# Phase-0 expert output added to the residual by accumulating gathers, with the tile-done counting of the first FFN re-based

A Trainium2 kernel in raw Bass, reviewed for correctness before it was run.

## The reference

~~~python
import numpy as np
import jax
import jax.numpy as jnp
def _softmax(x, axis=-1):
    return jax.nn.softmax(x, axis=axis)
def _gelu(x):
    return jax.nn.gelu(x, approximate=True)
def _silu(x):
    return jax.nn.silu(x)
def _sigmoid(x):
    return jax.nn.sigmoid(x)
def _layernorm(x, axis=-1, eps=1e-05):
    m = jnp.mean(x, axis=axis, keepdims=True)
    v = jnp.var(x, axis=axis, keepdims=True)
    return (x - m) / jnp.sqrt(v + eps)
def _scatter_add(tgt, idx, src, axis=0):
    return tgt.at[idx].add(src)
def _segment_sum(src, seg, n):
    return jax.ops.segment_sum(src, seg, n)
kernel_name = 'mk_macaron_d2_jaxref_r8_038523'
def setup_inputs(seed: int=0):
    np.random.seed(seed)
    _w = jnp.asarray
    def _L0_attn_setup():
        import jax, jax.numpy as jnp
        import numpy as np
        HEADS = 16
        key = jax.random.key(seed)
        k1, k2, k3 = jax.random.split(key, 3)
        b, n, c = (4, 512, 128)
        x = jax.random.normal(k1, (b, n, c), dtype=jnp.float32)
        qkv_w = jax.random.normal(k2, (c, c), dtype=jnp.float32) * c ** (-0.5)
        temp = jnp.ones((HEADS, 1), dtype=jnp.float32)
        out_w = jax.random.normal(k3, (c, c), dtype=jnp.float32) * c ** (-0.5)
        out_b = jnp.zeros((c,), dtype=jnp.float32)
        return {'x': x, 'qkv_w': qkv_w, 'temp': temp, 'out_w': out_w, 'out_b': out_b}
    _L0_attn_in = _L0_attn_setup()
    def _L0_ffn_setup():
        import jax, jax.numpy as jnp
        import numpy as np
        D_MODEL = 128
        D_FF = 512
        N_EXPERTS = 4
        key = jax.random.key(seed)
        ks = jax.random.split(key, 8)
        s_in = 1.0 / np.sqrt(D_MODEL)
        s_ff = 1.0 / np.sqrt(D_FF)
        x = jax.random.normal(ks[0], (4, 256, D_MODEL), dtype=jnp.float32)
        W1 = jax.random.uniform(ks[1], (N_EXPERTS, D_MODEL, D_FF), jnp.float32, -s_in, s_in)
        b1 = jax.random.uniform(ks[2], (N_EXPERTS, D_FF), jnp.float32, -s_in, s_in)
        W2 = jax.random.uniform(ks[3], (N_EXPERTS, D_FF, D_MODEL), jnp.float32, -s_ff, s_ff)
        b2 = jax.random.uniform(ks[4], (N_EXPERTS, D_MODEL), jnp.float32, -s_ff, s_ff)
        Wg = jax.random.uniform(ks[5], (D_MODEL, N_EXPERTS), jnp.float32, -s_in, s_in)
        bg = jax.random.uniform(ks[6], (N_EXPERTS,), jnp.float32, -s_in, s_in)
        return {'x': x, 'W1': W1, 'b1': b1, 'W2': W2, 'b2': b2, 'Wg': Wg, 'bg': bg}
    _L0_ffn_in = _L0_ffn_setup()
    def _L1_attn_setup():
        import jax, jax.numpy as jnp
        import numpy as np
        NUM_HEADS = 16
        ROPE_BASE = 10000.0
        ROPE_SCALE = 3.0
        def _rope_tables(L, head_dim, dtype):
            theta = 1.0 / ROPE_BASE ** (jnp.arange(0, head_dim, 2, dtype=jnp.float32) / head_dim) * ROPE_SCALE
            ang = jnp.arange(L, dtype=jnp.float32)[:, None] * theta[None, :]
            return (jnp.cos(ang).astype(dtype), jnp.sin(ang).astype(dtype))
        def _apply_rope(t, cos, sin):
            B, H, L, D = t.shape
            tr = t.reshape(B, H, L, D // 2, 2)
            real, imag = (tr[..., 0], tr[..., 1])
            c = cos[None, None, :, :]
            s = sin[None, None, :, :]
            out_real = real * c - imag * s
            out_imag = real * s + imag * c
            return jnp.stack([out_real, out_imag], axis=-1).reshape(B, H, L, D)
        key = jax.random.key(seed)
        k1, k2, k3 = jax.random.split(key, 3)
        B, L, C = (4, 256, 128)
        std = 1.0 / np.sqrt(C)
        x = jax.random.normal(k1, (B, L, C), dtype=jnp.float32)
        w_qkv = jax.random.normal(k2, (C, 3 * C), dtype=jnp.float32) * std
        w_proj = jax.random.normal(k3, (C, C), dtype=jnp.float32) * std
        b_proj = jnp.zeros((C,), dtype=jnp.float32)
        return {'x': x, 'w_qkv': w_qkv, 'w_proj': w_proj, 'b_proj': b_proj}
    _L1_attn_in = _L1_attn_setup()
    def _L1_ffn_setup():
        import jax, jax.numpy as jnp
        import numpy as np
        DMODEL = 128
        N_EXPERTS = 32
        EXPERT_SIZE = 64
        N_HEADS = 4
        WEIGHT_SCALE = 1.0
        key = jax.random.key(seed)
        k0, k1, k2, k3 = jax.random.split(key, 4)
        x = jax.random.normal(k0, (2, 256, DMODEL), dtype=jnp.float32)
        expert_sel = jax.random.normal(k1, (N_EXPERTS, DMODEL), dtype=jnp.float32) * DMODEL ** (-0.5)
        keys = jax.random.normal(k2, (N_EXPERTS, DMODEL, EXPERT_SIZE), dtype=jnp.float32) * DMODEL ** (-0.5)
        values = jax.random.normal(k3, (N_EXPERTS, EXPERT_SIZE, DMODEL), dtype=jnp.float32) * (N_EXPERTS * EXPERT_SIZE) ** (-0.5)
        return {'x': x, 'expert_sel': expert_sel, 'keys': keys, 'values': values}
    _L1_ffn_in = _L1_ffn_setup()
    _d = {'L0_attn_x': _L0_attn_in['x'], 'L0_attn_qkv_w': _L0_attn_in['qkv_w'], 'L0_attn_temp': _L0_attn_in['temp'], 'L0_attn_out_w': _L0_attn_in['out_w'], 'L0_attn_out_b': _L0_attn_in['out_b'], 'L0_ffn_W1': _L0_ffn_in['W1'], 'L0_ffn_b1': _L0_ffn_in['b1'], 'L0_ffn_W2': _L0_ffn_in['W2'], 'L0_ffn_b2': _L0_ffn_in['b2'], 'L0_ffn_Wg': _L0_ffn_in['Wg'], 'L0_ffn_bg': _L0_ffn_in['bg'], 'L1_attn_w_qkv': _L1_attn_in['w_qkv'], 'L1_attn_w_proj': _L1_attn_in['w_proj'], 'L1_attn_b_proj': _L1_attn_in['b_proj'], 'L1_ffn_expert_sel': _L1_ffn_in['expert_sel'], 'L1_ffn_keys': _L1_ffn_in['keys'], 'L1_ffn_values': _L1_ffn_in['values']}
    _x0 = _d['L0_attn_x']
    _d['L0_attn_x'] = jax.random.normal(jax.random.fold_in(jax.random.key(seed), 1), (16, 512, 128), dtype=_x0.dtype)
    del _x0
    return _d
def reference(L0_attn_x, L0_attn_qkv_w, L0_attn_temp, L0_attn_out_w, L0_attn_out_b, L0_ffn_W1, L0_ffn_b1, L0_ffn_W2, L0_ffn_b2, L0_ffn_Wg, L0_ffn_bg, L1_attn_w_qkv, L1_attn_w_proj, L1_attn_b_proj, L1_ffn_expert_sel, L1_ffn_keys, L1_ffn_values):
    def _L0_attn_ref(x, qkv_w, temp, out_w, out_b):
        import jax, jax.numpy as jnp
        import numpy as np
        HEADS = 16
        b, n, c = x.shape
        h = HEADS
        d = c // h
        w = jnp.einsum('bnc,oc->bno', x, qkv_w).reshape(b, n, h, d).transpose(0, 2, 1, 3)
        norm = jnp.sqrt(jnp.sum(w * w, axis=-2, keepdims=True))
        w_normed = w / jnp.maximum(norm, 1e-12)
        s = jnp.sum(w_normed * w_normed, axis=-1) * temp[None, :, :]
        pi = jax.nn.softmax(s, axis=1)
        pi_norm = pi / (jnp.sum(pi, axis=-1, keepdims=True) + 1e-08)
        dots = jnp.einsum('bhn,bhnd->bhd', pi_norm, w * w)
        attn = 1.0 / (1.0 + dots)
        out = -w * pi[..., None] * attn[:, :, None, :]
        out = out.transpose(0, 2, 1, 3).reshape(b, n, c)
        return jnp.einsum('bnc,oc->bno', out, out_w) + out_b
    def _L0_ffn_ref(x, W1, b1, W2, b2, Wg, bg):
        import jax, jax.numpy as jnp
        import numpy as np
        D_MODEL = 128
        D_FF = 512
        N_EXPERTS = 4
        gate_logits = jnp.einsum('bld,de->ble', x, Wg) + bg
        idx = jnp.argmax(jax.nn.softmax(gate_logits, axis=-1), axis=-1)
        h = jnp.einsum('bld,edf->belf', x, W1) + b1[None, :, None, :]
        h = jax.nn.gelu(h, approximate=False)
        y = jnp.einsum('belf,efd->beld', h, W2) + b2[None, :, None, :]
        onehot = jax.nn.one_hot(idx, N_EXPERTS, dtype=x.dtype)
        out = jnp.einsum('beld,ble->bld', y, onehot)
        return out
    def _L1_attn_ref(x, w_qkv, w_proj, b_proj):
        import jax, jax.numpy as jnp
        import numpy as np
        NUM_HEADS = 16
        ROPE_BASE = 10000.0
        ROPE_SCALE = 3.0
        def _rope_tables(L, head_dim, dtype):
            theta = 1.0 / ROPE_BASE ** (jnp.arange(0, head_dim, 2, dtype=jnp.float32) / head_dim) * ROPE_SCALE
            ang = jnp.arange(L, dtype=jnp.float32)[:, None] * theta[None, :]
            return (jnp.cos(ang).astype(dtype), jnp.sin(ang).astype(dtype))
        def _apply_rope(t, cos, sin):
            B, H, L, D = t.shape
            tr = t.reshape(B, H, L, D // 2, 2)
            real, imag = (tr[..., 0], tr[..., 1])
            c = cos[None, None, :, :]
            s = sin[None, None, :, :]
            out_real = real * c - imag * s
            out_imag = real * s + imag * c
            return jnp.stack([out_real, out_imag], axis=-1).reshape(B, H, L, D)
        B, L, C = x.shape
        H = NUM_HEADS
        D = C // H
        scale = D ** (-0.5)
        qkv = (x @ w_qkv).reshape(B, L, 3, H, D).transpose(2, 0, 3, 1, 4)
        q, k, v = (qkv[0], qkv[1], qkv[2])
        cos, sin = _rope_tables(L, D, x.dtype)
        q = _apply_rope(q, cos, sin)
        k = _apply_rope(k, cos, sin)
        attn = jnp.einsum('bhqd,bhkd->bhqk', q, k) * scale
        attn = jax.nn.softmax(attn, axis=-1)
        out = jnp.einsum('bhqk,bhkd->bhqd', attn, v)
        out = out.transpose(0, 2, 1, 3).reshape(B, L, C)
        return out @ w_proj + b_proj
    def _L1_ffn_ref(x, expert_sel, keys, values):
        import jax, jax.numpy as jnp
        import numpy as np
        DMODEL = 128
        N_EXPERTS = 32
        EXPERT_SIZE = 64
        N_HEADS = 4
        WEIGHT_SCALE = 1.0
        B, S, D = x.shape
        xt = x.reshape(-1, D)
        N = xt.shape[0]
        sel_logits = jnp.einsum('nd,ed->ne', xt, expert_sel)
        gates = jax.nn.sigmoid(sel_logits)
        sel_val, sel_idx = jax.lax.top_k(gates, N_HEADS)
        gate_full = jnp.zeros_like(gates).at[jnp.arange(N)[:, None], sel_idx].set(sel_val)
        scores = jax.nn.relu(jnp.einsum('nd,edf->nef', xt, keys))
        scores = scores * gate_full[:, :, None]
        out = jnp.einsum('nef,efv->nv', scores, values)
        return out.reshape(B, S, -1)
    x = L0_attn_x
    x = x + 0.5 * _L0_ffn_ref(_layernorm(x, axis=-1), L0_ffn_W1, L0_ffn_b1, L0_ffn_W2, L0_ffn_b2, L0_ffn_Wg, L0_ffn_bg)
    x = x + _L0_attn_ref(_layernorm(x, axis=-1), L0_attn_qkv_w, L0_attn_temp, L0_attn_out_w, L0_attn_out_b)
    x = x + 0.5 * _L0_ffn_ref(_layernorm(x, axis=-1), L0_ffn_W1, L0_ffn_b1, L0_ffn_W2, L0_ffn_b2, L0_ffn_Wg, L0_ffn_bg)
    x = x + 0.5 * _L1_ffn_ref(_layernorm(x, axis=-1), L1_ffn_expert_sel, L1_ffn_keys, L1_ffn_values)
    x = x + _L1_attn_ref(_layernorm(x, axis=-1), L1_attn_w_qkv, L1_attn_w_proj, L1_attn_b_proj)
    x = x + 0.5 * _L1_ffn_ref(_layernorm(x, axis=-1), L1_ffn_expert_sel, L1_ffn_keys, L1_ffn_values)
    return x
_drawn_inputs = setup_inputs
def setup_inputs(seed=0):
    import zlib
    import numpy as np
    out = dict(_drawn_inputs(seed))
    spreads = {'L0_attn_temp': (1.0, 0.2), 'L0_attn_out_b': (0.0, 0.1), 'L1_attn_b_proj': (0.0, 0.1)}
    factors = {}
    for name, (base, spread) in spreads.items():
        noise = np.random.default_rng([zlib.crc32(name.encode()), seed]).standard_normal(out[name].shape)
        drawn = base * np.exp(spread * noise) if base else spread * noise
        out[name] = jnp.asarray(drawn.astype(out[name].dtype))
    for name, factor in factors.items():
        out[name] = (out[name] * factor).astype(out[name].dtype)
    return out
~~~

## The kernel before

This version passed the check below.

Parts that the change does not touch are left out, as marked.

~~~python
from contextlib import ExitStack
import numpy as np
import concourse.bass as bass
from concourse import mybir
ALU = mybir.AluOpType
ACT = mybir.ActivationFunctionType
AXX = mybir.AxisListType.X
F32 = mybir.dt.float32
F32R = mybir.dt.float32r
BF16 = mybir.dt.bfloat16
FP16 = mybir.dt.float16
I32 = mybir.dt.int32
P = 128
D = 128
BATCH, SEQ = 16, 512
BLK = SEQ // P
TILES = BATCH
PAIRS = TILES // 2
HEADS, HD = 16, 8
E0, FF0 = 4, 512
FB0 = FF0 // P
E1, FF1 = 32, 64
# ... lines 23 to 25 left out
LEAD = 4
RING1 = 8
BIG = 3.0e38
LN_EPS = 1e-5
GROUPS, HPG = 4, 4
VC = 32
SCALE = HD ** -0.5
POOL_FB = (1, 3, 5, 7, 9, 11, 13, 15)
CUT = LEAD + 1
CHUNKS = 4
PER_CHUNK = FB1 // CHUNKS
AHEAD = 5
EARLY = 11
FIRST = (0, 0, TILES, 0, 0, TILES)
KIND = (0, 1, 0, 3, 4, 3)
TOKENS = BATCH * SEQ
REGION = TOKENS + SEQ
NB0 = TILES + E0 - 1
ROWS0 = REGION * E0
WCOL = 2 * FF0
WROW = WCOL + FB0 + 1
RING0 = 6
LEAD0 = 3
XR = 8
MOVES = 2
WB = 5
HP = 2
def token_constants():
# ... lines 54 to 59 left out
    s[0, 3, 0:BLK * E0] = np.tile(np.arange(E0) * REGION, BLK)
# ... lines 61 to 63 left out
    block = np.tile(np.arange(NB0), (E0 - 1, 1))
    row = np.concatenate([full.ravel(), below.ravel(), block.ravel(), -REGION * np.arange(1, E0)])
    c["plan"] = np.ascontiguousarray(np.tile(row.astype(np.float32), (P, 1)))
# ... lines 67 to 108 left out
def macaron(nc, x_in, w, const, out):
    whole = ExitStack()
    with whole:
        def sem(name):
            return whole.enter_context(nc.semaphore(name))
        def persistent(name, shape, dt=F32):
            return whole.enter_context(nc.sbuf_tensor(name, shape, dt))
        ps = whole.enter_context(nc.psum_tensor("ps", [P, 8, 512], F32))
# ... lines 117 to 133 left out
        def early_sb(name, shape, dt=F32):
            return early.enter_context(nc.sbuf_tensor(name, shape, dt))
# ... lines 136 to 150 left out
        over = early_sb("over", [P, E0, TILES])
        blocks_of = early_sb("blocks_of", [P, E0])
        part_sum = early_sb("part_sum", [P, E0 - 1, E0 - 1])
        ends = early_sb("ends", [P, E0 - 1])
        past = early_sb("past", [P, E0 - 1, NB0])
        start_of = early_sb("start_of", [P, E0 - 1, NB0])
        expert_f = early_sb("expert_f", [P, NB0])
        row_f = early_sb("row_f", [P, NB0])
        last_row = early_sb("last_row", [P, 1])
        begin_f = early_sb("begin_f", [P, NB0])
        table = early_sb("table", [P, 2 * NB0 + E0], I32)
        zeros = early_sb("zeros", [P, BLK, D])
        y_back_a = [early_sb(f"y_back_a{b}", [P, BLK, D]) for b in range(2)]
        stats0 = early_sb("stats0", [P, BLK, 6])
        xnT0 = early_sb("xnT0", [P, SEQ])
        mv0 = [early_sb(f"mv0_{b}", [P, BLK, 2]) for b in range(2)]
        ve0 = [early_sb(f"ve0_{b}", [P, BLK]) for b in range(2)]
        rs0 = [early_sb(f"rs0_{b}", [P, BLK]) for b in range(2)]
        mv1 = [early_sb(f"mv1_{b}", [P, BLK, 2]) for b in range(2)]
        ve1 = [early_sb(f"ve1_{b}", [P, BLK]) for b in range(2)]
        rs1 = [early_sb(f"rs1_{b}", [P, BLK]) for b in range(2)]
        qkv_f = early_sb("qkv_f", [P, 2, P])
        qkvT_hl = early_sb("qkvT_hl", [P, 2, P], F32R)
        out_b0 = early_sb("out_b0", [3, D])
        out_b0_part = [early_sb(f"out_b0_part{n}", [3, D], BF16) for n in range(3)]
# ... lines 176 to 179 left out
        with ExitStack() as first_own:
            xnr_a = [first_own.enter_context(nc.sbuf_tensor(f"xnr_a{b}", [P, BLK, D], F32)) for b in range(XR)]
            stage = [first_own.enter_context(nc.sbuf_tensor(f"stage{b}", [P, 2048], F32)) for b in range(2)]
        ffn0_own = ExitStack()
        def ffn0_sb(name, shape, dt=F32):
            return ffn0_own.enter_context(nc.sbuf_tensor(name, shape, dt))
# ... lines 186 to 195 left out
        sorted_x = nc.dram_tensor("sorted_x", (ROWS0, D), F32).ap()
        sorted_y = nc.dram_tensor("sorted_y", (NB0 * SEQ, D), F32).ap()
        w_dram = nc.dram_tensor("w_dram", (E0, P, WROW), F32).ap()
        att0_own = ExitStack()
        def att0_sb(name, shape, dt=F32):
            return att0_own.enter_context(nc.sbuf_tensor(name, shape, dt))
# ... lines 202 to 220 left out
        def ffn1_memory():
            with ExitStack() as own:
                def sb(name, shape, dt=F32):
                    return own.enter_context(nc.sbuf_tensor(name, shape, dt))
                m = dict(
                    gate_rows=[sb(f"gate_rows{b}", [P, FB1, SEQ]) for b in range(2)],
                    m32=sb("m32", [P, RING1, SEQ]),
                    hi=sb("hi", [P, RING1, SEQ], F32R), lo=sb("lo", [P, RING1, SEQ], F32R),
                    yT=sb("yT", [P, SEQ]), y_back=[sb(f"y_back_b{b}", [P, BLK, D]) for b in range(2)])
            return m
        routing = dict(
            logit=persistent("logit1", [P, BLK, E1]), top8=persistent("top8", [P, BLK, 8]),
            taken=persistent("taken", [P, BLK, E1]), sig=persistent("sig", [P, BLK, E1]),
            gate=persistent("gate", [P, BLK, E1]), gateT=persistent("gateT", [E1, SEQ]))
        ffn1_mem = dict(ffn1_memory(), **routing)
        y_back = {0: y_back_a, 2: ffn1_mem["y_back"]}
        gates_dram = nc.dram_tensor("gates_dram", (2, E1, SEQ), F32).ap()
        late = ExitStack()
        def late_sb(name, shape, dt=F32):
            return late.enter_context(nc.sbuf_tensor(name, shape, dt))
        w_qk = late_sb("w_qk", [P, 4, 2, P], F32R)
        w_v = late_sb("w_v", [P, P])
        out_b1 = late_sb("out_b1", [P, D])
        cos_t = late_sb("cos_t", [P, SEQ])
        sin_t = late_sb("sin_t", [P, SEQ])
        ident_r = late_sb("ident_r", [P, P], F32R)
        with ExitStack() as once_own:
            stage_l = once_own.enter_context(nc.sbuf_tensor("stage_l", [P, 4 * P], F32))
# ... lines 249 to 262 left out
        k_dram = nc.dram_tensor("k_dram", (HEADS, 3 * HD + 1, SEQ), F32).ap()
        q_dram = nc.dram_tensor("q_dram", (HEADS, 32, SEQ), F32).ap()
# ... lines 265 to 281 left out
        class Chain:
# ... lines 283 to 294 left out
            def settle_alone(self):
                pass_wait(self.eng, self.s, self.t * self.per + self.n)
        passed = {}
        def pass_wait(eng, s, value):
            if eng not in passed:
                passed[eng] = sem(f"passed{len(passed)}")
# ... lines 301 to 318 left out
        TR, SM = 0, 1
# ... lines 320 to 322 left out
        WT, SC, PT, PR, YA = 1, 2, 3, 4, 5
        LOGIT0 = {0: SM, 2: TR2}
        PASS1, PASS2, OB, MISC = 0, 2, 6, 7
        def wide(bank, rows=P, dt=F32):
            v = ps[0:rows, bank, :]
            return v if dt == F32 else v.bitcast(dt)
        def rows4(bank):
            return ps[:, bank, :].rearrange("p (b n) -> p b n", b=BLK)
        block = whole.enter_context(nc.Block())
# ... lines 332 to 338 left out
        def _(sp):
# ... lines 340 to 451 left out
            def save_heads(t, a, dram, name):
                pass_wait(sp, sig(4, "qk_hl"), t * 2 + a + 1)
                for c, part in enumerate(((0, 1, 0), (0, 0, 1))[a]):
                    sp.dma_start(dram[:, c * HD:c * HD + HD, :], qk_hl[:, a, part, :].bitcast(F32))\
                      .then_inc(sig(4, name), 16)
            def load_group(t, g, again):
                if g == 0:
                    pass_wait(sp, sig(4, "k_out"), t * 48 + 64)
                if not again:
                    pass_wait(sp, sig(4, "k_zero"), g + 1)
                if again:
                    pass_wait(sp, sig(4, "st"), t * 2 * HEADS - 2 * HEADS + 8 * g + 8)
                for j in range(HPG):
                    sp.dma_start(k_pad[32 * j:32 * j + 3 * HD + 1, HPG * g + j, :].bitcast(F32), k_dram[HPG * g + j])\
                      .then_inc(sig(4, "k_pad"), 16)
                if g == 0:
                    pass_wait(sp, sig(4, "q_out"), t * 48 + 48 + 16 * (32 - 3 * HD))
                if again or g > 1:
                    pass_wait(sp, sig(4, "qsh_sb"), t * GROUPS + g - 1)
                sp.dma_start(q_st[:, g % 2, :].bitcast(F32),
                             q_dram[HPG * g:HPG * g + HPG].rearrange("h r n -> (h r) n")).then_inc(sig(4, "q_in"), 16)
                pass_wait(sp, sig(4, "k_pad"), (t * GROUPS + g + 1) * 16 * HPG)
                pass_wait(sp, sig(4, "q_in"), (t * GROUPS + g + 1) * 16)
            def heads(t, again=True):
                save_heads(t, 0, k_dram, "k_out")
                save_heads(t, 1, q_dram, "q_out")
                if not again:
                    pass_wait(sp, sig(4, "k_zero"), 1)
                    sp.dma_start(w_o[:], views["w_o"]).then_inc(consts, 16)
                for g in range(GROUPS):
# ... lines 482 to 486 left out
            def store(t):
                pass_wait(sp, sig(5, "x_done"), t * 4 + (4 * TILES + 4))
                sp.dma_start(ov[:, bass.ds(t, 1)], xs[:, bass.ds(t, 1)]).then_inc(stored, 16)
            gates(TILES, 0)
            gates(TILES + 1, 1)
# ... lines 492 to 499 left out
        def _(pool):
            pool.memset(neg_half[:], -0.5)
            pool.memset(zeros[:], 0.0).then_inc(setup, 1)
            def rstd_of(ph):
                def head(t, p):
                    ve = sig(ph, "var_eps")
                    pass_wait(pool, sig(ph, "meanvar"), t + 1)
                    pool.tensor_scalar(var_eps[:], meanvar[:, :, 1], LN_EPS, None, ALU.add).then_inc(ve, 1)
                    pool.wait_ge(ve, t + 1)
                    pool.tensor_tensor(rstd[:], var_eps[:], neg_half[:], ALU.pow).then_inc(sig(ph, "rstd"), 1)
                return head
            def bias(t):
                pass_wait(pool, sig(4, "xn"), t + 1)
                xt = x[:, bass.ds(t * BLK, BLK), :]
                pool.tensor_tensor(xt, xt, out_b1[:].unsqueeze(1).broadcast_to([P, BLK, D]),
                                   ALU.add).then_inc(sig(4, "biased"), 1)
            def x_low4(t, p):
                pool.wait_ge(sig(4, "x_hi"), t + 1)
                pool.tensor_tensor(xnT_hl[p][:, 1, :], xnT[:], xnT_hl[p][:, 0, :].bitcast(F32),
                                   ALU.subtract).then_inc(sig(4, "x_lo"), 1)
            def rope_sum(t, a):
# ... lines 521 to 523 left out
                pool.tensor_tensor(rope[:, 2], rope[:, 0], rope[:, 1],
                                   ALU.add).then_inc(sig(4, "rope_sum"), 1)
            def rope_low(t, p, a):
                pool.wait_ge(sig(4, "qk_hi"), t * 2 + a + 1)
                pool.tensor_tensor(qk_hl[:, a, 1], rope[:, 2], qk_hl[:, a, 0].bitcast(F32),
                                   ALU.subtract).then_inc(sig(4, "qk_hl"), 1)
            def apply_norm4(t, first=False):
                pass_wait(pool, sig(4, "rstd"), t + 1)
                if not first:
                    pass_wait(pool, sig(4, "tr"), t)
                xt = x[:, bass.ds(t * BLK, BLK), :]
                every = [P, BLK, D]
# ... lines 536 to 538 left out
                pool.tensor_tensor(xn[:], xn[:], rstd[:].unsqueeze(2).broadcast_to(every),
                                   ALU.mult).then_inc(sig(4, "xn"), 1)
            def ahead4(t, p):
                x_low4(t, p)
# ... lines 543 to 546 left out
            def low_parts(ph, m):
                def apply_norm(t, first=False):
# ... lines 549 to 556 left out
                    pool.tensor_tensor(xn[:], xn[:], rstd[:].unsqueeze(2).broadcast_to(every),
                                       ALU.mult).then_inc(sig(ph, "xn"), 1)
                def step(t, fb, two_on, p=0, gather=False):
                    if fb in POOL_FB:
                        pool.wait_ge(sig(ph, "hi"), t * FB1 + fb + 1)
                        s = fb % RING1
                        pool.tensor_tensor(m["lo"][:, s], m["m32"][:, s], m["hi"][:, s].bitcast(F32),
                                           ALU.subtract).then_inc(sig(ph, "lo_pool"), 1)
                    if ph == 3 and gather and fb in (0, 2, 4, 6):
                        collect_on(t, 1 - p, fb // 2)
                    if fb == 10 and two_on:
                        rstd_of(ph)(t + 2, 0)
                    if fb == 12 and two_on:
                        apply_norm(t + 2)
                def collect_on(t, q, b):
                    if b == 0:
                        pass_wait(pool, sig(ph, "y_idx"), t + 1)
                    pool.indirect_dma_start(
                        y_back[2][q][:, b, :], None, sorted_y,
                        bass.IndirectOffsetOnAxis(ap=y_idx[:, q, b:b + 1], axis=0)).then_inc(back[q], 16)
                def head(t, p):
                    if ph == 3:
                        for n in range(3):
                            collect(2, n)
                    for n in range(2 if ph == 3 else 0):
                        rstd_of(ph)(t + n, p)
                        apply_norm(t + n, t + n == 0)
                    for fb in range(CUT):
                        step(t, fb, True, p, True)
                def body(t, p, more):
                    for fb in range(CUT, FB1):
# ... lines 588 to 620 left out
            def scatter(ph, t):
                pool.wait_ge(sig(ph, "row_of"), FIRST[ph] + t + 1)
                for b in range(BLK):
                    c = t * BLK + b
                    pool.indirect_dma_start(
                        sorted_x, bass.IndirectOffsetOnAxis(ap=row_of[:, c:c + 1], axis=0),
                        xnr[ph][t % XR][:, b, :], None).then_inc(moved[t // 4 % MOVES], 16)
            def collect(ph, t):
                if t == 0:
                    pool.wait_ge(sig(ph, "y_row"), ph // 2 + 1)
                    for q in range(2):
                        done = ph // 2 * NB0 + NB0
                        pool.wait_ge(y_there[q], 16 * ((done + 1 - q) // 2))
                if t >= 2:
                    pool.wait_ge(sig(ph, "x_done"), 4 * (FIRST[ph] + t - 1))
                for b in range(BLK):
                    c = t * BLK + b
                    pool.indirect_dma_start(
                        y_back[ph][t % 2][:, b, :], None, sorted_y,
                        bass.IndirectOffsetOnAxis(ap=y_row[:, c:c + 1], axis=0)).then_inc(back[t % 2], 16)
            pool.wait_ge(setup, 1)
            for t in range(2):
                root(0, t)
            for t in range(TILES):
                if t + 2 < TILES:
                    root(0, t + 2)
                scatter(0, t)
            barrier(pool, 1)
            for b in range(2):
                last = pool.memset(pi[b][:], 0.0)
            last.then_inc(setup, 1)
            for t in range(-6, TILES + 3):
# ... lines 653 to 664 left out
            for ph in (3, 4, 5):
                if ph in FFN1_PH:
                    over_tiles(pool, ph, *low_parts(ph, ffn1_mem)[0:2])
                    if ph == 3:
                        pool.wait_ge(back[0], 64 * (TILES + 1))
                else:
                    def head4(t, p):
# ... lines 672 to 689 left out
        def _(act):
            def copy(o, i):
                return act.activation(o, i, ACT.Copy)
            def transposed(ph, t, p):
                act.wait_ge(sig(ph, "tr"), t + 1)
                copy(xnT[:], wide(TR)).then_inc(sig(ph, "xnT"), 1)
                copy(xnT_hl[p][:, 0, :], wide(TR)).then_inc(sig(ph, "x_hi"), 1)
            def rows_in(ph, t):
                act.wait_ge(sig(ph, "tr"), FIRST[ph] + t + 1)
                copy(xnT0[:], wide(TR if ph == 0 else TR2)).then_inc(sig(ph, "xnT"), 1)
            def ffn0(ph):
                n0 = ph // 2 * NB0
                def x_high(i):
                    act.wait_ge(sig(ph, "xb"), n0 + i + 1)
                    copy(xb_hl[(n0 + i) % 2][:, 0, :], wide(XB)).then_inc(sig(ph, "xb_hi"), 1)
                def hidden(i, fb):
                    n = (n0 + i) * FB0 + fb
# ... lines 707 to 712 left out
                    act.wait_ge(sig(ph, "gelu"), n + 1)
                    copy(g_hi[:, n % RING0, :], g32[:, n % RING0, :]).then_inc(sig(ph, "g_hi"), 1)
                def y_out(i):
                    n = n0 + i
# ... lines 717 to 728 left out
            def sigmoid(ph, t):
                act.wait_ge(sig(ph, "logit"), t + 1)
                act.activation(ffn1_mem["sig"][:], ffn1_mem["logit"][:], ACT.Sigmoid).then_inc(sig(ph, "sigm"), 1)
            def gateT(ph, t):
                act.wait_ge(sig(ph, "gT"), t + 1)
                copy(ffn1_mem["gateT"][:], wide(TR, E1)).then_inc(sig(ph, "gateT"), 1)
            def rope_high(t, p, a):
                act.wait_ge(sig(4, "rope_sum"), t * 2 + a + 1)
                if not (isinstance(t, int) and t == 0):
                    act.wait_ge(sig(4, ("k_out", "q_out")[a]), t * 48 + (16, 16 * (32 - 3 * HD))[a])
                copy(qk_hl[:, a, 0], rope[:, 2]).then_inc(sig(4, "qk_hi"), 1)
            def ffn1(ph):
                m = ffn1_mem
                def high(t, fb):
                    act.wait_ge(sig(ph, "m"), t * FB1 + fb + 1)
                    copy(m["hi"][:, fb % RING1], m["m32"][:, fb % RING1]).then_inc(sig(ph, "hi"), 1)
                def y_out(t):
                    act.wait_ge(sig(ph, "y"), t + 1)
                    copy(m["yT"][:], wide(Y1)).then_inc(sig(ph, "yT"), 1)
                def step(t, p, fb, more, before=None):
                    high(t, fb)
# ... lines 750 to 779 left out
            def attention0():
                ph = 1
                for t in range(-2, TILES + 2):
                    def here(n):
                        return 0 <= t + n < TILES
                    if here(0):
                        act.wait_ge(sig(ph, "piT"), t + 1)
                        copy(piT[:], wide(PT)).then_inc(sig(ph, "piT_sb"), 1)
                    if here(1):
                        act.wait_ge(sig(ph, "s_shift"), t + 2)
# ... lines 790 to 798 left out
                    if here(2):
                        act.wait_ge(sig(ph, "w"), t + 3)
                        a = (t + 2) % 4
                        act.activation(wsq[a][:], wide(WT), ACT.Square, accum_out=norm2[:])\
                           .then_inc(sig(ph, "wsq"), 1)
                        copy(w32[a][:], wide(WT)).then_inc(sig(ph, "w32"), 1)
            def attention1():
                ph = 4
                def head_a(t, p):
                    act.wait_ge(sig(ph, "tr"), t + 1)
                    copy(xnT[:], wide(MISC)).then_inc(sig(ph, "xnT"), 1)
                    copy(xnT_hl[p][:, 0, :], wide(MISC)).then_inc(sig(ph, "x_hi"), 1)
                def head_b(t, p):
                    act.wait_ge(sig(ph, "v"), t + 1)
# ... lines 813 to 819 left out
                def o_out(t, g):
                    act.wait_ge(sig(ph, "pv"), t * GROUPS + g + 1)
                    copy(o_raw[:, g % 2, :], wide(OB)).then_inc(sig(ph, "o_raw"), 1)
                def project(t):
                    act.wait_ge(sig(ph, "oT"), t + 1)
                    copy(oT[:], wide(MISC)).then_inc(sig(ph, "oT_sb"), 1)
                def step(t, p, h, more, before=None):
                    n, q = t + 1, 1 - p
# ... lines 828 to 875 left out
        def _(dve):
            def copy(o, i):
                return dve.tensor_copy(o, i)
            def sub(o, a, b):
                return dve.tensor_tensor(o, a, b, ALU.subtract)
            once = Chain(dve, sem("dve_once"), 0)
            def unstage(n, pieces):
# ... lines 883 to 888 left out
                once.settle()
                dve.sem_inc(unstaged, 1)
            def flat(ap):
                dims = "abcd"[:len(ap.shape) - 1]
                return ap if len(ap.shape) == 2 else ap.rearrange(f"p {' '.join(dims)} -> p ({' '.join(dims)})")
            def x_block(ph, t, b):
                return x[:, bass.ds((t - FIRST[ph]) * BLK + b, 1), :]
            def x_tile(ph, t):
                return x[:, bass.ds((t - FIRST[ph]) * BLK, BLK), :]
            def normalise(ph, t):
                if not (isinstance(t, int) and t == 0):
                    dve.wait_ge(sig(ph, "xn"), t)
                pass_wait(dve, sig(ph - 1, "x_done"), (t - FIRST[ph] + FIRST[ph - 1]) * 4 + 4)
                for b in range(BLK):
                    last = dve.bn_stats(stats[:, b, :], x_block(ph, t, b))
                last.then_inc(sig(ph, "stats"), 1)
                pass_wait(dve, sig(ph, "stats"), t + 1)
                for b in range(BLK):
                    last = dve.bn_aggr(meanvar[:, b, :], stats[:, b, :])
                last.then_inc(sig(ph, "meanvar"), 1)
            def x_low(ph, t, p):
                dve.wait_ge(sig(ph, "x_hi"), t + 1)
                sub(xnT_hl[p][:, 1, :], xnT[:], xnT_hl[p][:, 0, :].bitcast(F32)).then_inc(sig(ph, "x_lo"), 1)
            def attention0_weights():
                dve.wait_ge(consts, 16 * 6)
# ... lines 914 to 924 left out
                once.step(dve.tensor_scalar(out_b0_3[:], out_b0_part[0][:], small[0:3, 3:4], None, ALU.mult))
                for n in (1, 2):
                    once.settle()
                    once.step(dve.scalar_tensor_tensor(out=out_b0_3[:], in0=out_b0_part[n][:],
                                                       scalar=small[0:3, 3 + n:4 + n], in1=out_b0_3[:],
                                                       op0=ALU.mult, op1=ALU.add))
                once.settle()
            def moments(ph, t):
                if ph == 1:
                    n, st, mv, ve = t, stats, mv1[t % 2], ve1[t % 2]
                else:
                    n, st, mv, ve = FIRST[ph] + t, stats0, mv0[t % 2], ve0[t % 2]
                if ph > 0:
                    dve.wait_ge(sig(ph - 1, "x_done"), 4 * t + 4)
                elif t in x_cuts:
                    dve.wait_ge(x_part[x_cuts.index(t)], 16)
                if n > 0:
                    dve.wait_ge(sig(ph, "meanvar"), n)
                for b in range(BLK):
                    last = dve.bn_stats(st[:, b, :], x[:, t * BLK + b, :])
                last.then_inc(sig(ph, "stats"), 1)
                dve.wait_ge(sig(ph, "stats"), n + 1)
                for b in range(BLK):
                    last = dve.bn_aggr(mv[:, b, :], st[:, b, :])
                last.then_inc(sig(ph, "meanvar"), 1)
                dve.wait_ge(sig(ph, "meanvar"), n + 1)
                dve.tensor_scalar(ve[:], mv[:, :, 1], LN_EPS, None, ALU.add).then_inc(sig(ph, "var_eps"), 1)
            def apply_norm(ph, t):
                if ph == 1:
# ... lines 954 to 965 left out
            def choose(ph, t):
                rc.tile(FIRST[ph] + t)
                dve.wait_ge(sig(ph, "lg"), FIRST[ph] + t + 1)
                lg = lg0(ph)
                rc.step(dve.tensor_tensor(logit[:], lg, gate_b[:].unsqueeze(1).broadcast_to(bc0), ALU.add))
# ... lines 971 to 980 left out
                dve.tensor_tensor(onehot[:, t * BLK:t * BLK + BLK], equal[:], first[:].unsqueeze(2).broadcast_to(bc0),
                                  ALU.is_equal).then_inc(sig(ph, "hot"), 1)
            def place(ph, t):
                dve.wait_ge(sig(ph, "rank"), FIRST[ph] + t + 1)
                rank = ps[:, RK, 0:BLK * E0].rearrange("p (b e) -> p b e", e=E0)
                rc.step(dve.tensor_tensor(picked[:], rank, onehot[:, t * BLK:t * BLK + BLK], ALU.mult))
                rc.settle()
                dve.tensor_reduce(row_of[:, t * BLK:t * BLK + BLK], picked[:], AXX, ALU.max)\
                   .then_inc(sig(ph, "row_of"), 1)
            def add_back(ph, t):
                dve.wait_ge(back[t % 2], 64 * (ph // 2 * (TILES // 2) + t // 2 + 1))
                xt = x[:, t * BLK:t * BLK + BLK, :]
                dve.scalar_tensor_tensor(out=xt, in0=y_back[ph][t % 2][:], scalar=0.5, in1=xt, op0=ALU.mult,
                                         op1=ALU.add).then_inc(sig(ph, "x_done"), 4)
            def ffn0(ph):
                turn = ph // 2
                n0 = turn * NB0
                pc = Chain(dve, sig(ph, "plan_steps"), 17)
                def plan_blocks():
                    pc.tile(turn)
                    dve.wait_ge(sig(ph, "counted"), turn + 1)
                    total = ps[:, RK, 0:E0]
                    dve.tensor_copy(table[:, 2 * NB0:2 * NB0 + E0], total).then_inc(sig(ph, "totals"), 1)
                    k0 = E0 * TILES
                    k1 = k0 + (E0 - 1) * (E0 - 1)
# ... lines 1006 to 1038 left out
                def plan_back():
# ... lines 1040 to 1050 left out
                    dve.tensor_tensor(y_row[:, 0:TILES * BLK], row_of[:], y_row_f[:], ALU.add)\
                       .then_inc(sig(ph, "y_row"), 1)
                def split_w(i, part):
                    n = n0 + i
# ... lines 1055 to 1057 left out
                    if part == 1 and n >= 2:
                        dve.wait_ge(sig(ph, "yb"), n - 1)
                    copy(w_hl[n % 2][:, 0, c], w_blk[n % WB][:, c]).then_inc(sig(ph, "w_split"), 1)
                    dve.wait_ge(sig(ph, "w_split"), 4 * n + 2 * part + 1)
                    sub(w_hl[n % 2][:, 1, c], w_blk[n % WB][:, c], w_hl[n % 2][:, 0, c].bitcast(F32))\
# ... lines 1063 to 1065 left out
                    dve.wait_ge(sig(ph, "xb_hi"), n0 + i + 1)
                    sub(xb_hl[q][:, 1, :], wide(XB), xb_hl[q][:, 0, :].bitcast(F32)).then_inc(sig(ph, "xb_lo"), 1)
                def g_low(i, fb):
                    n = (n0 + i) * FB0 + fb
                    dve.wait_ge(sig(ph, "g_hi"), n + 1)
                    sub(g_lo[:, n % RING0], g32[:, n % RING0], g_hi[:, n % RING0].bitcast(F32))\
                        .then_inc(sig(ph, "g_lo"), 1)
                def y_rows(i):
                    n = n0 + i
                    dve.wait_ge(sig(ph, "yb_tr"), n + 1)
                    if n >= 2:
                        dve.wait_ge(y_there[n % 2], 16 * (n // 2))
                    copy(yb_rows[n % 2][:], rows4(YB)).then_inc(sig(ph, "yb_rows"), 1)
                plan_blocks()
                split_w(0, 0)
                x_low_part(0)
                split_w(0, 1)
                for i in range(NB0):
                    for fb in range(FB0):
                        g_low(i, fb)
                        if fb == 0 and i > 1:
                            y_rows(i - 2)
                        if fb == 1 and i + 1 < NB0:
                            split_w(i + 1, 0)
                        if fb == 2 and i + 1 < NB0:
# ... lines 1091 to 1122 left out
            def rotary(t, i, bank=MISC):
# ... lines 1124 to 1126 left out
                dve.tensor_tensor(rope[:, i % 2], wide(bank), (cos_t, sin_t)[i % 2][:],
                                  ALU.mult).then_inc(sig(4, "qk_read"), 1)
            def attention1_weights():
                dve.wait_ge(consts, 16 * 10)
# ... lines 1131 to 1138 left out
            def ffn1(ph):
# ... lines 1140 to 1145 left out
                def add_y(t):
                    dve.wait_ge(sig(ph, "y_rows"), t + 1)
                    dve.scalar_tensor_tensor(out=x_tile(ph, t), in0=rows4(YR), scalar=0.5, in1=x_tile(ph, t),
                                             op0=ALU.mult, op1=ALU.add).then_inc(sig(ph, "x_done"), 4)
                def step(t, p, fb, more, before=None, two_on=False):
                    dve.wait_ge(sig(ph, "h"), t * FB1 + fb + 1)
                    if fb % PER_CHUNK == 0:
                        dve.wait_ge(gate_in[fb // PER_CHUNK], t * 32 + 32)
                    dve.scalar_tensor_tensor(out=m["m32"][:, fb % RING1], in0=wide(h1_bank[fb]), scalar=0.0,
                                             in1=m["gate_rows"][p][:, fb], op0=ALU.max,
                                             op1=ALU.mult).then_inc(sig(ph, "m"), 1)
                    if fb > 0:
                        low(t, fb - 1)
                    elif before is not None:
                        low(before, FB1 - 1)
                    if ph == 3 and two_on and fb == 13:
                        dve.tensor_copy(y_idx[:, p], y_row[:, bass.ds((t + 4) * BLK, BLK)])\
                           .then_inc(sig(ph, "y_idx"), 1)
                    if ph == 3 and two_on and fb == 8:
                        dve.wait_ge(back[p], (t - p) * 32 + 64 * (TILES // 2 + 2))
                        dve.scalar_tensor_tensor(out=x_tile(ph, t + 2), in0=y_back[2][p][:], scalar=0.5,
                                                 in1=x_tile(ph, t + 2), op0=ALU.mult, op1=ALU.add)\
                           .then_inc(sig(2, "x_done"), 4)
                    if two_on and fb == 9:
                        normalise(ph, t + 2)
                    if more and fb == 2:
                        x_low(ph, t + 1, 1 - p)
                    if more and fb in (3, 4, 5):
                        top(ph, t + 1, fb - 3)
                    if before is not None and fb == 4:
                        add_y(before)
                def head(t, p):
                    if ph == 3:
                        for n in range(2):
                            add_back(2, n)
                            normalise(ph, t + n)
                        dve.tensor_copy(y_idx[:, 1], y_row[:, 3 * BLK:4 * BLK]).then_inc(sig(ph, "y_idx"), 1)
                        x_low(ph, t, p)
                        for stage_ in range(3):
# ... lines 1185 to 1207 left out
            def attention0():
# ... lines 1209 to 1211 left out
                def scaled(t):
                    hc.n = 0
                    hc.tile(t)
# ... lines 1215 to 1240 left out
                def minus_attn(t, k):
                    bc_.n = 0
                    bc_.tile(t)
# ... lines 1244 to 1256 left out
                def attended(t, k):
                    dve.wait_ge(sig(ph, "w32"), t + 1)
                    dve.scalar_tensor_tensor(out=outT[:], in0=w32[k][:], scalar=dots[:, 0:1], in1=pi_rows[:],
                                             op0=ALU.mult, op1=ALU.mult).then_inc(sig(ph, "outT"), 1)
                def add_y(t):
                    dve.wait_ge(sig(ph, "y"), t + 1)
                    dve.tensor_tensor(x_tile(ph, t), x_tile(ph, t), rows4(YA), ALU.add)\
                       .then_inc(sig(ph, "x_done"), 4)
                for t in range(-5, TILES + 2):
                    def here(n):
# ... lines 1267 to 1273 left out
                    if here(-1):
                        add_y(t - 1)
                        moments(2, t - 1)
                    if here(1):
                        shifted(t + 1)
                        softmax(t + 1, (t + 1) % 2)
                    if here(2):
                        x_low(ph, t + 2, t % 2)
                    if here(-2):
                        choose(2, t - 2)
                    if here(0):
                        minus_attn(t, t % 4)
                    if here(5):
                        add_back(0, t + 5)
                    if here(4):
                        moments(1, t + 4)
                    if here(-2):
                        place(2, t - 2)
                    if here(0):
                        attended(t, t % 4)
            def attention1():
                ph = 4
                def maxima(t, g, j, blocks=range(BLK)):
                    for b in blocks:
                        dve.wait_ge(sig(ph, "s1"), (t * GROUPS + g) * 16 + 4 * j + b + 1)
                        c = 32 * j + 3 * HD
                        dve.tensor_reduce(shift[:, g % 2, b, c:c + 1], wide(PASS1 + b % 2), AXX,
                                          ALU.max, negate=True).then_inc(sig(ph, "qmax"), 1)
                def shifted_queries(t, g):
                    dve.wait_ge(sig(ph, "qsh"), t * GROUPS + g + 1)
                    dve.tensor_tensor(q_sh[:, g % 2], wide(MISC), q_st[:, g % 2].bitcast(F32),
                                      ALU.add).then_inc(sig(ph, "qsh_sb"), 1)
                def output(t, g):
                    dve.wait_ge(sig(ph, "o_rows"), t * GROUPS + g + 1)
# ... lines 1308 to 1312 left out
                    dve.tensor_tensor(to, o[:, :, :, 0:HD],
                                      o_rcp.unsqueeze(3).broadcast_to([P, BLK, HPG, HD]),
                                      ALU.mult).then_inc(sig(ph, "o_all"), 1)
                def head(t, p):
                    def zero_keys(g):
# ... lines 1318 to 1330 left out
                def add_projected(t):
                    dve.wait_ge(sig(ph, "y"), t + 1)
                    dve.wait_ge(sig(ph, "biased"), t + 1)
                    dve.tensor_tensor(x_tile(ph, t), x_tile(ph, t), rows4(MISC), ALU.add)\
                       .then_inc(sig(ph, "x_done"), 4)
                def moments_of(t, blocks):
                    if blocks[0] == 0:
                        dve.wait_ge(sig(ph, "xn"), t)
                        pass_wait(dve, sig(3, "x_done"), t * 4 + 4)
                    for b in blocks:
                        last = dve.bn_stats(stats[:, b, :], x_block(ph, t, b))
                    if blocks[-1] == BLK - 1:
                        last.then_inc(sig(ph, "stats"), 1)
                def moments_done(t):
                    pass_wait(dve, sig(ph, "stats"), t + 1)
                    for b in range(BLK):
                        last = dve.bn_aggr(meanvar[:, b, :], stats[:, b, :])
# ... lines 1348 to 1843 left out
def kernel(**inputs):
# ... lines 1845 to 1867 left out
    for name, v in data.items():
        v = np.ascontiguousarray(v)
        arrays[f"in_{name}"] = v
        d[name] = nc.dram_tensor(f"in_{name}", v.shape, mybir.dt.from_np(v.dtype), kind="ExternalInput").ap()
    out = nc.dram_tensor("out_0", (BATCH, SEQ, D), F32, kind="ExternalOutput").ap()
# ... lines 1873 to 1891 left out
~~~

## The change

The first mixture-of-experts pass stops gathering expert rows into a staging buffer that VectorE then adds to the residual. Pool now issues indirect gathers with `compute_op=ALU.add` straight into `x`, and the factor 0.5 is applied earlier, when `y_rows` evacuates PSUM. This removes `y_back_a` and one VectorE pass per tile from the attention loop. Phase 1 waits on the `back` semaphores instead of `x_done`, and the phase-2 `x_done` counts now start from zero.

~~~diff
--- before.py
+++ after.py
@@ -159,9 +159,8 @@
         last_row = early_sb("last_row", [P, 1])
         begin_f = early_sb("begin_f", [P, NB0])
         table = early_sb("table", [P, 2 * NB0 + E0], I32)
         zeros = early_sb("zeros", [P, BLK, D])
-        y_back_a = [early_sb(f"y_back_a{b}", [P, BLK, D]) for b in range(2)]
         stats0 = early_sb("stats0", [P, BLK, 6])
         xnT0 = early_sb("xnT0", [P, SEQ])
         mv0 = [early_sb(f"mv0_{b}", [P, BLK, 2]) for b in range(2)]
         ve0 = [early_sb(f"ve0_{b}", [P, BLK]) for b in range(2)]
@@ -232,9 +231,9 @@
             logit=persistent("logit1", [P, BLK, E1]), top8=persistent("top8", [P, BLK, 8]),
             taken=persistent("taken", [P, BLK, E1]), sig=persistent("sig", [P, BLK, E1]),
             gate=persistent("gate", [P, BLK, E1]), gateT=persistent("gateT", [E1, SEQ]))
         ffn1_mem = dict(ffn1_memory(), **routing)
-        y_back = {0: y_back_a, 2: ffn1_mem["y_back"]}
+        y_back = ffn1_mem["y_back"]
         gates_dram = nc.dram_tensor("gates_dram", (2, E1, SEQ), F32).ap()
         late = ExitStack()
         def late_sb(name, shape, dt=F32):
             return late.enter_context(nc.sbuf_tensor(name, shape, dt))
@@ -571,9 +570,9 @@
                 def collect_on(t, q, b):
                     if b == 0:
                         pass_wait(pool, sig(ph, "y_idx"), t + 1)
                     pool.indirect_dma_start(
-                        y_back[2][q][:, b, :], None, sorted_y,
+                        y_back[q][:, b, :], None, sorted_y,
                         bass.IndirectOffsetOnAxis(ap=y_idx[:, q, b:b + 1], axis=0)).then_inc(back[q], 16)
                 def head(t, p):
                     if ph == 3:
                         for n in range(3):
@@ -630,15 +629,19 @@
                     pool.wait_ge(sig(ph, "y_row"), ph // 2 + 1)
                     for q in range(2):
                         done = ph // 2 * NB0 + NB0
                         pool.wait_ge(y_there[q], 16 * ((done + 1 - q) // 2))
-                if t >= 2:
-                    pool.wait_ge(sig(ph, "x_done"), 4 * (FIRST[ph] + t - 1))
+                if ph == 2 and t >= 2:
+                    pool.wait_ge(sig(ph, "x_done"), 4 * (t - 1))
                 for b in range(BLK):
                     c = t * BLK + b
-                    pool.indirect_dma_start(
-                        y_back[ph][t % 2][:, b, :], None, sorted_y,
-                        bass.IndirectOffsetOnAxis(ap=y_row[:, c:c + 1], axis=0)).then_inc(back[t % 2], 16)
+                    rows = bass.IndirectOffsetOnAxis(ap=y_row[:, c:c + 1], axis=0)
+                    if ph == 0:
+                        pool.indirect_dma_start(x[:, c, :], None, sorted_y, rows,
+                                                compute_op=ALU.add).then_inc(back[t % 2], 16)
+                    else:
+                        pool.indirect_dma_start(y_back[t % 2][:, b, :], None, sorted_y,
+                                                rows).then_inc(back[t % 2], 16)
             pool.wait_ge(setup, 1)
             for t in range(2):
                 root(0, t)
             for t in range(TILES):
@@ -897,9 +900,9 @@
                 return x[:, bass.ds((t - FIRST[ph]) * BLK, BLK), :]
             def normalise(ph, t):
                 if not (isinstance(t, int) and t == 0):
                     dve.wait_ge(sig(ph, "xn"), t)
-                pass_wait(dve, sig(ph - 1, "x_done"), (t - FIRST[ph] + FIRST[ph - 1]) * 4 + 4)
+                pass_wait(dve, sig(ph - 1, "x_done"), (t - FIRST[ph]) * 4 + 4)
                 for b in range(BLK):
                     last = dve.bn_stats(stats[:, b, :], x_block(ph, t, b))
                 last.then_inc(sig(ph, "stats"), 1)
                 pass_wait(dve, sig(ph, "stats"), t + 1)
@@ -933,10 +936,12 @@
                 if ph == 1:
                     n, st, mv, ve = t, stats, mv1[t % 2], ve1[t % 2]
                 else:
                     n, st, mv, ve = FIRST[ph] + t, stats0, mv0[t % 2], ve0[t % 2]
-                if ph > 0:
-                    dve.wait_ge(sig(ph - 1, "x_done"), 4 * t + 4)
+                if ph == 1:
+                    dve.wait_ge(back[t % 2], 64 * (t // 2 + 1))
+                elif ph == 2:
+                    dve.wait_ge(sig(1, "x_done"), 4 * t + 4)
                 elif t in x_cuts:
                     dve.wait_ge(x_part[x_cuts.index(t)], 16)
                 if n > 0:
                     dve.wait_ge(sig(ph, "meanvar"), n)
@@ -989,9 +994,9 @@
                    .then_inc(sig(ph, "row_of"), 1)
             def add_back(ph, t):
                 dve.wait_ge(back[t % 2], 64 * (ph // 2 * (TILES // 2) + t // 2 + 1))
                 xt = x[:, t * BLK:t * BLK + BLK, :]
-                dve.scalar_tensor_tensor(out=xt, in0=y_back[ph][t % 2][:], scalar=0.5, in1=xt, op0=ALU.mult,
+                dve.scalar_tensor_tensor(out=xt, in0=y_back[t % 2][:], scalar=0.5, in1=xt, op0=ALU.mult,
                                          op1=ALU.add).then_inc(sig(ph, "x_done"), 4)
             def ffn0(ph):
                 turn = ph // 2
                 n0 = turn * NB0
@@ -1074,9 +1079,13 @@
                     n = n0 + i
                     dve.wait_ge(sig(ph, "yb_tr"), n + 1)
                     if n >= 2:
                         dve.wait_ge(y_there[n % 2], 16 * (n // 2))
-                    copy(yb_rows[n % 2][:], rows4(YB)).then_inc(sig(ph, "yb_rows"), 1)
+                    if ph == 0:
+                        dve.tensor_scalar(yb_rows[n % 2][:], rows4(YB), 0.5, None, ALU.mult)\
+                           .then_inc(sig(ph, "yb_rows"), 1)
+                    else:
+                        copy(yb_rows[n % 2][:], rows4(YB)).then_inc(sig(ph, "yb_rows"), 1)
                 plan_blocks()
                 split_w(0, 0)
                 x_low_part(0)
                 split_w(0, 1)
@@ -1162,9 +1171,9 @@
                         dve.tensor_copy(y_idx[:, p], y_row[:, bass.ds((t + 4) * BLK, BLK)])\
                            .then_inc(sig(ph, "y_idx"), 1)
                     if ph == 3 and two_on and fb == 8:
                         dve.wait_ge(back[p], (t - p) * 32 + 64 * (TILES // 2 + 2))
-                        dve.scalar_tensor_tensor(out=x_tile(ph, t + 2), in0=y_back[2][p][:], scalar=0.5,
+                        dve.scalar_tensor_tensor(out=x_tile(ph, t + 2), in0=y_back[p][:], scalar=0.5,
                                                  in1=x_tile(ph, t + 2), op0=ALU.mult, op1=ALU.add)\
                            .then_inc(sig(2, "x_done"), 4)
                     if two_on and fb == 9:
                         normalise(ph, t + 2)
@@ -1282,10 +1291,8 @@
                     if here(-2):
                         choose(2, t - 2)
                     if here(0):
                         minus_attn(t, t % 4)
-                    if here(5):
-                        add_back(0, t + 5)
                     if here(4):
                         moments(1, t + 4)
                     if here(-2):
                         place(2, t - 2)
~~~

## The check

The check is the build for the chip, then a run in the instruction-level simulator with its race detector on. The run must end, and the outputs must be finite and agree with the reference within bounds. The ways it can end:

A. it passes
B. a data race: two accesses to the same memory (SBUF, PSUM or DRAM) that nothing orders, a PSUM bank conflict among them
C. a semaphore race: a wait that different increments can meet, or an increment or clear that is not ordered with a wait and can change what the wait sees
D. deadlock or hang: instructions wait on each other for ever, whether the build finds the cycle, the simulator stops, or the run times out
E. NaN or inf turns up in an output or on the way
F. wrong values: finite, but they differ from the reference by more than the check allows
G. a read of memory that was never written or still holds another tile's data, or an access out of bounds
H. the build refuses the kernel: no space, an operand or instruction that the hardware rules do not allow, or a check of the builder such as low-precision accumulation
I. the chip stops the program with an error

## The review, before the run

**1. `back[0]` and `back[1]` in phase 0 (least trusted).**
- Each tile adds 4 × 16 = 64 to `back[t % 2]`, so tiles 0, 2, 4, … share `back[0]`. The reader is now `dve.wait_ge(back[t % 2], 64 * (t // 2 + 1))` in `moments(1, t)`.
- Before the change, `collect(0, t)` with t >= 2 waited for `x_done` of tile t-2. That protected `y_back_a`, and it also kept two tiles of one parity from being in flight on one semaphore. The new guard is `if ph == 2 and t >= 2`, so phase 0 has no such wait.
- What remains is whatever else Pool waits for in its loop `for t in range(-6, TILES + 3)`, whose body is not shown. The start at -6 fits `collect(0, t + 6)`. VectorE runs `moments(1, t + 4)` in its trip t, so the matching Pool square root is probably for tile t+4.
- If the gather precedes that root in the trip, Pool issues tiles 0, 1 and 2 at trips -6, -5 and -4 with no wait on `back` or its consumer between them. `wait_ge(back[0], 64)` can then be met by, say, three DMAs of tile 0 and one of tile 2. In steady state Pool knows only that `moments(1, t + 3)` is done when it issues tile t+6, while tile t+4 may still be landing.
- The same queue gives no rescue. The Trainium skill's DMA page says DMAs are not ordered by queue, and that two in flight on one semaphore can satisfy a wait early.
- If the root for t+4 came first, its `var_eps` wait would imply that the `back` wait for t+4 had passed, and the change would be clean. The bounds -6 and +3 suggest that gathers and scatters open the trip: `place(2, t - 2)` ends VectorE's trip, so a scatter of t-3 belongs at the start of Pool's trip. The old lookahead of 6 also fits two buffers with the gather first.
- Elsewhere the code avoids such mixing: `moved[t // 4 % MOVES]`, `y_there[n % 2]` with a wait before reuse, and one `x_part` per cut.

**2. `x` as the DMA destination.** Phase-0 readers of `x` are VectorE's `bn_stats` and `apply_norm`. They precede `y_row` in VectorE order, and Pool waits on `y_row` before tile 0. The slices `x[:, c, :]` are disjoint across b and t, so no two accumulates touch the same bytes. Later readers depend on item 1.

**3. `x_done` re-basing.** Phases 0 and 2 share the semaphore, and phase 0 no longer increments it.
- `collect(2, 2)` waits for 4, which `add_back(2, 0)` gives.
- `normalise(3, t + 2)` waits for 4t + 12. Two head adds plus t + 1 loop adds give 4(t + 3), which is equal.
- For phase 5, `FIRST[4]` is 0, so dropping that term changes nothing.
- `moments(2, t)` still waits on `sig(1, "x_done")`.
- No visible wait keeps the old base.

**4. `back` totals.** Phase 0 still leaves 8 × 64 on each parity, so the `TILES // 2` offsets in `add_back(2, …)` and the loop wait hold.

**5. Numerics.** `tensor_scalar(…, 0.5, None, ALU.mult)` is exact in fp32 and only for phase 0. Phase 2 still copies and applies 0.5 later. No double or missing factor.

**6. Build.** An accumulating DMA is allowed from GpSimd; dtypes are all fp32 and shapes are [128, 128]. That `indirect_dma_start` takes `compute_op` with an SBUF destination is not shown, a small risk.

**7. Memory.** Dropping `y_back_a` frees 4 KiB per partition and shifts later early tensors together. Overlaps with later phases remain separated by phase ordering as far as visible. `y_back` of `ffn1_mem` is written only after all `y_there` counts.

**8. Hang.** Removing a wait cannot add a cycle. The new `back` waits have enough increments.

Chances: A 27%, B 9%, C 53%, D 3%, E 0.5%, F 2%, G 1%, H 4%, I 0.5%.

Forecast: C.

## The result

The version failed with a semaphore race.

~~~text
SemaphoreRace: DVE (I-6414) waits for semaphore $113 back0 >= 64, which can be met by Pool (I-2115) (incremented it to 16), Pool (I-2118) (incremented it to 32), Pool (I-2121) (incremented it to 48), Pool (I-2124) (incremented it to 64) and also by Pool (I-2139) (incremented it to 80), Pool (I-2142) (incremented it to 96), Pool (I-2145) (incremented it to 112), Pool (I-2148) (incremented it to 128): on hardware the wait may pass after either.
~~~

## The repair

A later version passed the same check. Against the failing version:

~~~diff
--- before.py
+++ after.py
@@ -624,19 +624,21 @@
                     pool.indirect_dma_start(
                         sorted_x, bass.IndirectOffsetOnAxis(ap=row_of[:, c:c + 1], axis=0),
                         xnr[ph][t % XR][:, b, :], None).then_inc(moved[t // 4 % MOVES], 16)
             def collect(ph, t):
                 if t == 0:
                     pool.wait_ge(sig(ph, "y_row"), ph // 2 + 1)
                     for q in range(2):
                         done = ph // 2 * NB0 + NB0
                         pool.wait_ge(y_there[q], 16 * ((done + 1 - q) // 2))
-                if ph == 2 and t >= 2:
+                if t >= 2 and ph == 0:
+                    pool.wait_ge(sig(1, "stats"), t - 1)
+                elif t >= 2:
                     pool.wait_ge(sig(ph, "x_done"), 4 * (t - 1))
                 for b in range(BLK):
                     c = t * BLK + b
                     rows = bass.IndirectOffsetOnAxis(ap=y_row[:, c:c + 1], axis=0)
                     if ph == 0:
                         pool.indirect_dma_start(x[:, c, :], None, sorted_y, rows,
                                                 compute_op=ALU.add).then_inc(back[t % 2], 16)
                     else:
                         pool.indirect_dma_start(y_back[t % 2][:, b, :], None, sorted_y,
~~~

## Why

**The cause.** The `back` wait for tile t moved from `add_back(0, t)` to `moments(1, t)` with its count unchanged, as `dve.wait_ge(back[t % 2], 64 * (t // 2 + 1))`. The edit that decides is the other one. In `collect`, the guard `if t >= 2` became `if ph == 2 and t >= 2`, so phase 0 lost its only visible wait between two tiles of one parity.

**What the old guard did.** `collect(0, t)` used to wait for `x_done` at `4 * (t - 1)`. `add_back(0, t - 2)` supplied that count, and only after its own wait on `back[t % 2]`. The guard protected the staging buffer. It also kept a second tile's increments off a `back` semaphore until the first tile's wait had passed. Once the gathers landed in `x`, no staging buffer was left to protect, but the second need remained.

**The message in numbers.** A tile issues `BLK` = 512 / 128 = 4 gathers, each adding 16 to `back[t % 2]`, so 64 per tile.
- Phase 0 is the first user of `back`. On `back[0]`, tile 0 moves the count to 16, 32, 48 and 64. These are I-2115, I-2118, I-2121 and I-2124.
- Tile 1 goes to `back[1]`.
- Tile 2 moves `back[0]` to 80, 96, 112 and 128. These are I-2139, I-2142, I-2145 and I-2148.
- The wait for 64 on `back[0]` belongs to `moments(1, 0)`. VectorE reaches it through `if here(4): moments(1, t + 4)` at t = -4.

The instruction numbers step by 3. The gap from 2124 to 2139 holds exactly four more such numbers, 2127 to 2136, which fit tile 1's four gathers. If the numbers follow code order, Pool emits nothing else between tile 1 and tile 2. That is an inference, because the body of Pool's loop is left out.

Pool could therefore issue tile 2 while tile 0 was still in flight. A count of 64 may then mix increments of both tiles, and it no longer proves that tile 0 has landed. The tool objects to exactly this.

**What the repair does.** The curing lines are `if t >= 2 and ph == 0:` and `pool.wait_ge(sig(1, "stats"), t - 1)`.
- In `moments(1, t - 2)`, the last `bn_stats` raises that semaphore to t - 1.
- That instruction follows, in VectorE order, the wait `back[t % 2] >= 64 * ((t - 2) // 2 + 1)`.
- So tile t's gathers are issued only after the wait for tile t - 2 has passed. For tile 2 this is `stats >= 1`, which comes after the wait for 64.

At most one tile per parity is then in flight against an open wait. This is a real ordering and does not merely quiet the checker. Gathers still run at most two tiles ahead of VectorE's `back` wait, as before the change.

`elif t >= 2:` only restates the phase-2 guard, if `collect` is called for phases 0 and 2 alone; the printed call is `collect(2, n)`, and the phase-0 call is in lines left out.

**Not part of the fault.** The repair leaves alone the accumulating gather, the factor 0.5 in `y_rows`, the re-based `x_done` counts and the removal of `y_back_a`. They passed with it.

**Not settled.** The tool names only tiles 0 and 2. Whether later pairs of tiles would have been reported too depends on lines left out.

## On a chip

Yes, harm is possible: the wait for tile 0 could pass on a mix of tile 0's and tile 2's completions, and `bn_stats` could then read parts of `x` before the expert output was added, giving wrong values with no error. This rests on the code and on the Trainium skill's page "DMA: Bandwidth & Descriptors", which says two DMAs in flight on one semaphore can meet a wait early and reports this seen on trn2 in one test program. This kernel was not run on a chip.

## The review in hindsight

The review forecast C and named the place first. The step that decided it was to ask what the deleted wait did besides guarding `y_back_a`: it "also kept two tiles of one parity from being in flight on one semaphore." It then counted tiles 0, 1 and 2 at trips -6, -5 and -4 and described a wait for 64 met by DMAs of tile 0 and tile 2. Those are the tiles the tool's counts point to.

The order of gather and root inside Pool's trip was not printed. The review said so and gave the case in which the change would be clean. The tool's message fits its choice of the gather first.

One supporting argument contains a slip: "`place(2, t - 2)` ends VectorE's trip". The printed loop runs `if here(0): attended(t, t % 4)` after it, so `place` is last only in trips where `here(0)` is false. The conclusion did not depend on this alone.

The doubt left open under build, whether `indirect_dma_start` takes `compute_op` with an SBUF destination, did not come true in the repaired version, which keeps that line and passed.

## What to carry to other kernels

When a buffer is removed, list everything its reuse guard ordered before deleting the guard. It may also have kept two DMA groups from sharing a semaphore while an earlier wait was still open. For each DMA semaphore shared by alternating tiles, check that the issuer of the next group is ordered after the waiter of the previous one, or has itself waited for the previous group's full count; issue order on one queue does not supply that. One candidate for that ordering is a wait on a signal the consumer already raises after its own wait, as `sig(1, "stats")` is here; whatever else the old guard protected has to be checked separately.
